# A change to a kernel

A Trainium2 kernel in Tile for eight cores. Each change is traced through the code before it is run; then its result is given, and at the end why.

## The reference

~~~python
import numpy as np
import jax
import jax.numpy as jnp
def _softmax(x, axis=-1):
    return jax.nn.softmax(x, axis=axis)
def _gelu(x):
    return jax.nn.gelu(x, approximate=True)
def _silu(x):
    return jax.nn.silu(x)
def _sigmoid(x):
    return jax.nn.sigmoid(x)
def _layernorm(x, axis=-1, eps=1e-05):
    m = jnp.mean(x, axis=axis, keepdims=True)
    v = jnp.var(x, axis=axis, keepdims=True)
    return (x - m) / jnp.sqrt(v + eps)
def _scatter_add(tgt, idx, src, axis=0):
    return tgt.at[idx].add(src)
def _segment_sum(src, seg, n):
    return jax.ops.segment_sum(src, seg, n)
kernel_name = 'mk_recurrent_d1_jaxref_r4_34a3f0'
def setup_float32(seed: int=0):
    np.random.seed(seed)
    _w = jnp.asarray
    def _L0_attn_setup():
        import jax, jax.numpy as jnp
        import numpy as np
        EPS = 1e-06
        def _l2_norm(t):
            inv = 1.0 / jnp.linalg.norm(t, ord=2, axis=-2)
            return t * inv[:, None, :]
        key = jax.random.key(0)
        ks = jax.random.split(key, 8)
        B, C, D = (16, 512, 256)
        s = 1.0 / np.sqrt(D)
        return {'x': jax.random.normal(ks[0], (B, C, D), dtype=jnp.float32), 'Wq': jax.random.normal(ks[1], (D, D), dtype=jnp.float32) * s, 'bq': jnp.zeros((D,), dtype=jnp.float32), 'Wk': jax.random.normal(ks[2], (D, D), dtype=jnp.float32) * s, 'bk': jnp.zeros((D,), dtype=jnp.float32), 'Wv': jax.random.normal(ks[3], (D, D), dtype=jnp.float32) * s, 'bv': jnp.zeros((D,), dtype=jnp.float32), 'gamma': jax.random.normal(ks[4], (1,), dtype=jnp.float32) * 0.1}
    _L0_attn_in = _L0_attn_setup()
    def _L0_ffn_setup():
        import jax, jax.numpy as jnp
        import numpy as np
        BLOCK = 16
        _GRID = jnp.array([0.0, 0.5, 1.0, 1.5, 2.0, 3.0, 4.0, 6.0], dtype=jnp.float32)
        _MID = jnp.array([0.25, 0.75, 1.25, 1.75, 2.5, 3.5, 5.0], dtype=jnp.float32)
        def fp4_quant_dequant(x):
            shape = x.shape
            xb = x.reshape(shape[:-1] + (shape[-1] // BLOCK, BLOCK))
            scale = jnp.max(jnp.abs(xb), axis=-1, keepdims=True) / 6.0
            scale = jnp.maximum(scale, jnp.float32(1e-12))
            xn = xb / scale
            idx = jnp.searchsorted(_MID, jnp.abs(xn))
            q = _GRID[idx] * jnp.sign(xn) * scale
            return q.reshape(shape)
        def fp4_linear(x, w):
            xq = fp4_quant_dequant(x)
            wq = fp4_quant_dequant(w)
            return jnp.einsum('bsk,nk->bsn', xq, wq)
        key = jax.random.key(0)
        k1, k2, k3, k4 = jax.random.split(key, 4)
        H, I = (256, 704)
        x = jax.random.normal(k1, (4, 1024, H), dtype=jnp.float32)
        w_gate = jax.random.normal(k2, (I, H), dtype=jnp.float32) * 0.02
        w_up = jax.random.normal(k3, (I, H), dtype=jnp.float32) * 0.02
        w_down = jax.random.normal(k4, (H, I), dtype=jnp.float32) * 0.02
        return {'x': x, 'w_gate': w_gate, 'w_up': w_up, 'w_down': w_down}
    _L0_ffn_in = _L0_ffn_setup()
    _d = {'L0_attn_x': _L0_attn_in['x'], 'L0_attn_Wq': _L0_attn_in['Wq'], 'L0_attn_bq': _L0_attn_in['bq'], 'L0_attn_Wk': _L0_attn_in['Wk'], 'L0_attn_bk': _L0_attn_in['bk'], 'L0_attn_Wv': _L0_attn_in['Wv'], 'L0_attn_bv': _L0_attn_in['bv'], 'L0_attn_gamma': _L0_attn_in['gamma'], 'L0_ffn_w_gate': _L0_ffn_in['w_gate'], 'L0_ffn_w_up': _L0_ffn_in['w_up'], 'L0_ffn_w_down': _L0_ffn_in['w_down']}
    _x0 = _d['L0_attn_x']
    _d['L0_attn_x'] = jax.random.normal(jax.random.fold_in(jax.random.key(0), 1), (4, 2048, 256), dtype=_x0.dtype)
    del _x0
    return _d
def reference_float32(L0_attn_x, L0_attn_Wq, L0_attn_bq, L0_attn_Wk, L0_attn_bk, L0_attn_Wv, L0_attn_bv, L0_attn_gamma, L0_ffn_w_gate, L0_ffn_w_up, L0_ffn_w_down):
    def _L0_attn_ref(x, Wq, bq, Wk, bk, Wv, bv, gamma):
        import jax, jax.numpy as jnp
        import numpy as np
        EPS = 1e-06
        def _l2_norm(t):
            inv = 1.0 / jnp.linalg.norm(t, ord=2, axis=-2)
            return t * inv[:, None, :]
        B, C, L = x.shape
        Q = x @ Wq.T + bq
        K = x @ Wk.T + bk
        V = x @ Wv.T + bv
        Q = jnp.transpose(_l2_norm(Q), (0, 2, 1))
        K = _l2_norm(K)
        tailor_sum = 1.0 / (L + jnp.einsum('bnc,bc->bn', Q, jnp.sum(K, axis=-1) + EPS))
        value_sum = jnp.sum(V, axis=-1)[:, :, None]
        matrix = jnp.einsum('bmn,bcn->bmc', K, V)
        matrix_sum = value_sum + jnp.einsum('bnm,bmc->bcn', Q, matrix)
        weight_value = matrix_sum * tailor_sum[:, None, :]
        return x + gamma * weight_value
    def _L0_ffn_ref(x, w_gate, w_up, w_down):
        import jax, jax.numpy as jnp
        import numpy as np
        BLOCK = 16
        _GRID = jnp.array([0.0, 0.5, 1.0, 1.5, 2.0, 3.0, 4.0, 6.0], dtype=jnp.float32)
        _MID = jnp.array([0.25, 0.75, 1.25, 1.75, 2.5, 3.5, 5.0], dtype=jnp.float32)
        def fp4_quant_dequant(x):
            shape = x.shape
            xb = x.reshape(shape[:-1] + (shape[-1] // BLOCK, BLOCK))
            scale = jnp.max(jnp.abs(xb), axis=-1, keepdims=True) / 6.0
            scale = jnp.maximum(scale, jnp.float32(1e-12))
            xn = xb / scale
            idx = jnp.searchsorted(_MID, jnp.abs(xn))
            q = _GRID[idx] * jnp.sign(xn) * scale
            return q.reshape(shape)
        def fp4_linear(x, w):
            xq = fp4_quant_dequant(x)
            wq = fp4_quant_dequant(w)
            return jnp.einsum('bsk,nk->bsn', xq, wq)
        gate = fp4_linear(x, w_gate)
        y = fp4_linear(x, w_up)
        h = jax.nn.silu(gate) * y
        return fp4_linear(h, w_down)
    x = L0_attn_x
    xn = _layernorm(x, axis=-1)
    s = _L0_attn_ref(xn, L0_attn_Wq, L0_attn_bq, L0_attn_Wk, L0_attn_bk, L0_attn_Wv, L0_attn_bv, L0_attn_gamma)
    g = _silu(_L0_ffn_ref(xn, L0_ffn_w_gate, L0_ffn_w_up, L0_ffn_w_down))
    x = x + s * g
    return x
_drawn_inputs = setup_float32
def setup_float32(seed=0):
    import zlib
    import numpy as np
    out = dict(_drawn_inputs(seed))
    spreads = {'L0_attn_bq': (0.0, 0.8), 'L0_attn_bk': (0.0, 0.8), 'L0_attn_bv': (0.0, 0.8)}
    factors = {'L0_attn_Wq': 8.0,
     'L0_attn_Wk': 8.0,
     'L0_attn_Wv': 8.0,
     'L0_ffn_w_gate': 3.967,
     'L0_ffn_w_up': 3.855,
     'L0_ffn_w_down': 3.838}
    for name, (base, spread) in spreads.items():
        noise = np.random.default_rng([zlib.crc32(name.encode()), seed]).standard_normal(out[name].shape)
        drawn = base * np.exp(spread * noise) if base else spread * noise
        out[name] = jnp.asarray(drawn.astype(out[name].dtype))
    for name, factor in factors.items():
        out[name] = (out[name] * factor).astype(out[name].dtype)
    return out
def setup_inputs():
    return {k: jnp.asarray(v).astype(jnp.bfloat16) for k, v in setup_float32(0).items()}
def reference(**inputs):
    out = reference_float32(**{k: v.astype(jnp.float32) for k, v in inputs.items()})
    return jax.tree.map(lambda v: v.astype(jnp.bfloat16), out)
~~~

## The kernel

This version passes the check below.

~~~python
import concourse.bass as bass
from concourse import mybir
from concourse.masks import make_identity
from concourse.libnrt import PhysicalAddress, get_dma_mask_from_physical, logical_to_physical_core_id
BF = mybir.dt.bfloat16
F16 = mybir.dt.float16
F32 = mybir.dt.float32
U16 = mybir.dt.uint16
A = mybir.AluOpType
AF = mybir.ActivationFunctionType
X = mybir.AxisListType.X
ENG = mybir.EngineType
P = 128
NT = 8
D = 256
NI = 704
SH = 2.0 ** 14
HS = 2.0 ** -4
CTOK = 2048.0
def input_shard_spec():
    return {
        "L0_attn_x": (("core_a", "core_b"), "hbm", None),
        "L0_ffn_w_gate": ("core_a", None),
        "L0_ffn_w_up": ("core_a", None),
        "L0_ffn_w_down": (("core_a", "core_b", "hbm"), None),
    }
def _phys(arm, rank):
    base = arm.logical - arm.logical % 8
    return PhysicalAddress.from_phys(
        logical_to_physical_core_id(base + rank, arm.node_id_4, trn_type="TRN2"))
def _mask(src, dst):
    return get_dma_mask_from_physical(src.phys, dst.phys)
def kernel(tc, ins, outs):
    nc = tc.nc
    V, S, G, T = nc.vector, nc.scalar, nc.gpsimd, nc.tensor
    out = outs[0]
    pieces = [[0, 1], [2, 3], [4, 5], [6], [7]]
    x = ins["L0_attn_x"][0].rearrange("(p t) d -> p t d", p=P)
    ov = out[:, :, :].rearrange("b (h p t) d -> p (b h) (t d)", h=2, p=P)
    with (
        tc.sbuf_pool(name="sb", bufs=1) as sb,
        tc.sbuf_pool(name="wk", bufs=3) as wk,
        tc.psum_pool(name="ps", bufs=1) as ps,
    ):
        xs = [sb.tile([P, 2, D], BF, name=f"xs{g}") for g in range(4)]
        for g in range(4):
            nc.sync.dma_start(out=xs[g][:], in_=x[:, 2 * g:2 * g + 2, :])
        pid = nc.scalar.partition_id()
        wraw = sb.tile([88, 2, D], BF, name="wraw")
        joff = nc.scalar.snap((pid % 4) * 4)
        for k, nm in enumerate(("L0_ffn_w_gate", "L0_ffn_w_up")):
            src = ins[nm].rearrange("(b j) k -> b j k", j=16)[:, bass.ds(joff, 4), :]
            nc.scalar.dma_start(out=wraw[:, k, :], in_=src)
        wdraw = sb.tile([64, 22, 16], BF, name="wdraw")
        for h in range(2):
            nc.scalar.dma_start(out=wdraw[32 * h:32 * h + 32, :, :],
                                in_=ins["L0_ffn_w_down"][:, 352 * h:352 * h + 352].rearrange("n (b j) -> n b j", j=16))
        wqk = sb.tile([P, 2, 2, D], BF, name="wqk")
        for k, nm in enumerate(("L0_attn_Wq", "L0_attn_Wk")):
            nc.sync.dma_start(out=wqk[:, k, :, :], in_=ins[nm].rearrange("(c p) d -> p c d", p=P))
        wv = sb.tile([P, 2, D + 1], BF, name="wv")
        nc.sync.dma_start(out=wv[:, :, 0:D], in_=ins["L0_attn_Wv"].rearrange("(c p) d -> p c d", p=P))
        brow = sb.tile([1, 3 * D], BF, name="brow")
        for k, nm in enumerate(("L0_attn_bq", "L0_attn_bk", "L0_attn_bv")):
            nc.sync.dma_start(out=brow[:, k * D:(k + 1) * D], in_=ins[nm][None, :])
        gam = sb.tile([P, 1], BF, name="gam")
        nc.sync.dma_start(out=gam[:], in_=ins["L0_attn_gamma"][None, :].to_broadcast((P, 1)))
        id32 = sb.tile([P, P], F32, name="id32")
        make_identity(nc, id32[:])
        idh = sb.tile([P, P], F16, name="idh")
        idb = sb.tile([P, P], BF, name="idb")
        V.tensor_copy(idh[:], id32[:])
        V.tensor_copy(idb[:], id32[:])
        oneb = sb.tile([P, P], BF, name="oneb")
        G.memset(oneb[:], 1.0)
        oneh = sb.tile([P, P], F16, name="oneh")
        G.memset(oneh[:], 1.0)
        mhalf = sb.tile([P, 4], F32, name="mhalf")
        G.memset(mhalf[:], -0.5)
        cnt = sb.tile([1, 1], BF, name="cnt")
        G.memset(cnt[:], CTOK)
        def fp4_scale(sc, rv, mx, floor, sh=SH):
            V.tensor_scalar(out=sc, in0=mx, scalar1=sh / 6.0, scalar2=floor * sh, op0=A.mult, op1=A.max)
            V.reciprocal(rv, sc)
        def tie_down(rv):
            V.tensor_scalar(out=rv, in0=rv, scalar1=1.0 - 2.0 ** -14, scalar2=None, op0=A.mult)
        def fp4_round(z):
            zu = z.bitcast(U16)
            V.tensor_scalar(out=zu, in0=zu, scalar1=255.0, scalar2=None, op0=A.add)
            V.tensor_scalar(out=zu, in0=zu, scalar1=0xFE00, scalar2=None, op0=A.bitwise_and)
        def fp4_round32(y, z, t, n):
            hi = z.bitcast(U16).rearrange("p (n two) -> p n two", two=2)[:, :, 1]
            V.tensor_scalar(out=t.bitcast(U16), in0=hi, scalar1=0x7F80, scalar2=None, op0=A.bitwise_and)
            V.tensor_scalar(out=t, in0=t, scalar1=1.0, scalar2=96.0, op0=A.max, op1=A.mult)
            V.tensor_tensor(out=y, in0=z, in1=t, op=A.add)
            V.tensor_tensor(out=y, in0=y, in1=t, op=A.subtract)
        wgu_m = sb.tile([P, 4, 88], F16, name="wgu_m")
        wgu = sb.tile([P, 8, 4, 88], F16, name="wgu")
        wd_m = sb.tile([P, 6, 32], BF, name="wd_m")
        wd = sb.tile([P, 8, 6, 32], BF, name="wd")
        S_m = sb.tile([P, 3 * D], BF, name="S_m")
        S_r = sb.tile([P, 3 * D], BF, name="S_r")
        rc = [sb.tile([P, 7, len(pc) * D], BF, name=f"rc{i}") for i, pc in enumerate(pieces)]
        ot = [sb.tile([P, len(pc), D], BF, name=f"ot{i}") for i, pc in enumerate(pieces)]
        with tc.collective(
            replica_groups=[list(range(8))],
            shared_outs=[wgu[:], wd[:], S_r[:]] + [r[:] for r in rc],
            sems=3 + len(pieces),
        ) as cc:
            wmx = sb.tile([88, 2, 16], F32, name="wmx")
            wsc = sb.tile([88, 2, 16], F32, name="wsc")
            wrv = sb.tile([88, 2, 16], F32, name="wrv")
            V.tensor_reduce(out=wmx[:], in_=wraw[:].rearrange("p g (b j) -> p g b j", j=16), op=A.max, axis=X,
                            apply_absolute_value=True)
            fp4_scale(wsc[:], wrv[:], wmx[:], 1e-12, 1.0)
            tie_down(wrv[:])
            wz = sb.tile([88, 2, 16, 16], F32, name="wz")
            wy = sb.tile([88, 2, 16, 16], BF, name="wy")
            wt_ = sb.tile([88, 512], BF, name="wt_")
            V.tensor_tensor(out=wz[:], in0=wraw[:].rearrange("p g (b j) -> p g j b", j=16),
                            in1=wrv[:, :, None, :].to_broadcast((88, 2, 16, 16)), op=A.mult)
            fp4_round32(wy[:].rearrange("p g j b -> p (g j b)"), wz[:].rearrange("p g j b -> p (g j b)"), wt_[:], 512)
            wq_ = sb.tile([88, 2, 16, 16], F16, name="wq_")
            V.tensor_tensor(out=wq_[:], in0=wy[:], in1=wsc[:, :, None, :].to_broadcast((88, 2, 16, 16)), op=A.mult)
            wtp = ps.tile([P, 4, 88], F16, name="wtp", tag="tr", bufs=2)
            wqf = wq_[:].rearrange("p g j b -> p (g j b)")
            for hc in range(2):
                for k in range(2):
                    o = k * D + hc * P
                    T.transpose(wtp[:, hc * 2 + k, :], wqf[:, o:o + P], idh[:88, :88])
            S.activation(wgu_m[:].rearrange("p c (j b) -> p c j b", j=4),
                         wtp[:].rearrange("p c (b j) -> p c j b", j=4), AF.Copy)
            inc_w = cc.remote_dma_broadcast_einops(
                wgu[:].rearrange("p r c f -> p r (c f)"), wgu_m[:].rearrange("p c f -> p (c f)"),
                remote_sem=cc.sems[0], repeat="R p f -> S p R f")
            cc.wait_inc(cc.sems[0], inc_w, acquire=[wgu[:]])
            xn = [sb.tile([P, 2, D], F16, name=f"xn{g}") for g in range(4)]
            xf = [sb.tile([P, 2, D], F32, name=f"xf{g}") for g in range(4)]
            xT = sb.tile([P, NT, 4, P], F16, name="xT")
            Sp = ps.tile([P, 2, D], F32, name="Sp", tag="o")
            up_ = ps.tile([P, D], F32, name="u_p", tag="at")
            def ln(g):
                st = wk.tile([P, 2, 6], F32, name="st")
                mv = wk.tile([P, 2, 2], F32, name="mv")
                for t in range(2):
                    V.bn_stats(st[:, t, :], xs[g][:, t, :])
                    V.bn_aggr(mv[:, t, :], st[:, t, :])
                ve = wk.tile([P, 2], F32, name="ve")
                rs = wk.tile([P, 2], F32, name="rs")
                nb = wk.tile([P, 2], F32, name="nb")
                G.tensor_scalar(out=ve[:], in0=mv[:, :, 1], scalar1=1e-5, scalar2=None, op0=A.add)
                G.tensor_tensor(out=rs[:], in0=ve[:], in1=mhalf[:, 0:2], op=A.pow)
                V.scalar_tensor_tensor(out=nb[:], in0=mv[:, :, 0], scalar=-1.0, in1=rs[:], op0=A.mult, op1=A.mult)
                for t in range(2):
                    S.activation(xf[g][:, t, :], xs[g][:, t, :], AF.Identity, scale=rs[:, t:t + 1], bias=nb[:, t:t + 1])
                S.activation(xn[g][:], xf[g][:], AF.Copy)
                for t in range(2):
                    tt = 2 * g + t
                    for c in range(2):
                        T.matmul(Sp[:, c, :], lhsT=xn[g][:, t, c * P:(c + 1) * P], rhs=xn[g][:, t, :],
                                 start=(tt == 0), stop=(tt == NT - 1), skip_group_check=True)
                    T.matmul(up_[:], lhsT=oneh[:], rhs=xn[g][:, t, :], start=(tt == 0), stop=(tt == NT - 1))
            def xquant(g):
                xmx = wk.tile([P, 2, 16], F32, name="xmx")
                xsc = wk.tile([P, 2, 16], F32, name="xsc")
                xsh = wk.tile([P, 2, 16], F16, name="xsh")
                xrv = wk.tile([P, 2, 16], F32, name="xrv")
                V.tensor_reduce(out=xmx[:], in_=xf[g][:].rearrange("p t (b j) -> p t b j", j=16), op=A.max, axis=X,
                                apply_absolute_value=True)
                fp4_scale(xsc[:], xrv[:], xmx[:], 1e-12, 1.0)
                G.tensor_copy(xsh[:], xsc[:])
                xz = wk.tile([P, 2, 16, 16], F32, name="xz")
                xy = wk.tile([P, 2, 16, 16], BF, name="xy")
                xt_ = wk.tile([P, 512], BF, name="xt_")
                for t in range(2):
                    G.tensor_tensor(out=xz[:, t], in0=xf[g][:, t, :].rearrange("p (b j) -> p j b", j=16),
                                    in1=xrv[:, t, None, :].to_broadcast((P, 16, 16)), op=A.mult)
                fp4_round32(xy[:].rearrange("p t j b -> p (t j b)"), xz[:].rearrange("p t j b -> p (t j b)"), xt_[:], 512)
                xq = wk.tile([P, 2, 16, 16], F16, name="xq")
                V.tensor_tensor(out=xq[:], in0=xy[:], in1=xsh[:, :, None, :].to_broadcast((P, 2, 16, 16)), op=A.mult)
                for t in range(2):
                    xp = ps.tile([P, 4, P], F16, name="xp", tag="tr", bufs=2)
                    xqf = xq[:, t].rearrange("p j b -> p (j b)")
                    for c in range(2):
                        T.transpose(xp[:, 2 + c, :], xqf[:, c * P:(c + 1) * P], idh[:])
                    for c in range(2):
                        T.transpose(xp[:, c, :], xn[g][:, t, c * P:(c + 1) * P], idh[:])
                    S.activation(xT[:, 2 * g + t], xp[:], AF.Copy)
            def exchange():
                for arm in tc.SwitchCoreId([ENG.Pool], n=128):
                    peer = _phys(arm, (arm.logical % 8) ^ 1)
                    m = _mask(arm.pa, peer)
                    assert bin(m).count("1") == 16
                    cc.remote_dma(S_r[:], S_m[:], remote_sem=cc.sems[2], pid=peer.pnc, routing_id=peer.rid, dma_engine_mask=m)
                cc.wait_inc(cc.sems[2], 16, acquire=[S_r[:]])
            def down_weights():
                dmx = sb.tile([64, 22], F32, name="dmx")
                dsc = sb.tile([64, 22], F32, name="dsc")
                drv = sb.tile([64, 22], F32, name="drv")
                V.tensor_reduce(out=dmx[:], in_=wdraw[:], op=A.max, axis=X, apply_absolute_value=True)
                fp4_scale(dsc[:], drv[:], dmx[:], 1e-12, 1.0)
                tie_down(drv[:])
                dz = sb.tile([64, 16, 22], F32, name="dz")
                dy = sb.tile([64, 16, 22], BF, name="dy")
                dt_ = sb.tile([64, 352], BF, name="dt_")
                V.tensor_tensor(out=dz[:], in0=wdraw[:].rearrange("p b j -> p j b"),
                                in1=drv[:, None, :].to_broadcast((64, 16, 22)), op=A.mult)
                fp4_round32(dy[:].rearrange("p j b -> p (j b)"), dz[:].rearrange("p j b -> p (j b)"), dt_[:], 352)
                dq = sb.tile([64, 352], BF, name="dq")
                V.tensor_tensor(out=dq[:].rearrange("p (j b) -> p j b", j=16), in0=dy[:],
                                in1=dsc[:, None, :].to_broadcast((64, 16, 22)), op=A.mult)
                dtp = ps.tile([P, 3, 64], BF, name="dtp", tag="tr", bufs=2)
                for c in range(3):
                    n = min(P, 352 - c * P)
                    T.transpose(dtp[:n, c, :], dq[:, c * P:c * P + n], idb[:64, :64])
                G.memset(wd_m[:], 0.0)
                wdv = wd_m[:].rearrange("p (h c) n -> p h c n", h=2)
                S.activation(wdv[:, :, 0:2, :], dtp[:, 0:2, :].rearrange("p c (h n) -> p h c n", h=2), AF.Copy)
                S.activation(wdv[:96, :, 2, :], dtp[:96, 2, :].rearrange("p (h n) -> p h n", h=2), AF.Copy)
                inc_d = cc.remote_dma_broadcast_einops(
                    wd[:].rearrange("p r c n -> p r (c n)"), wd_m[:].rearrange("p c n -> p (c n)"),
                    remote_sem=cc.sems[1], repeat="R p f -> S p R f")
                cc.wait_inc(cc.sems[1], inc_d, acquire=[wd[:]])
            WS = sb.tile([P, D + 1], F32, name="WS")
            wT = sb.tile([P, 2, 2 * D], BF, name="wT")
            A16 = sb.tile([P, 2, D], F16, name="A16")
            crow = sb.tile([1, D], F16, name="crow")
            def attn_prep():
                for dc in range(2):
                    wp = ps.tile([P, 4, P], BF, name="wp", tag="tr", bufs=2)
                    for k in range(2):
                        for c in range(2):
                            T.transpose(wp[:, 2 * k + c, :], wqk[:, k, c, dc * P:(dc + 1) * P], idb[:])
                    S.activation(wT[:, dc, :], wp[:].rearrange("p a b -> p (a b)"), AF.Copy)
                bvc = ps.tile([P, 2], F32, name="bvc", tag="at")
                for c in range(2):
                    T.matmul(bvc[:, c:c + 1], lhsT=brow[:, 512 + c * P:512 + (c + 1) * P], rhs=oneb[0:1, 0:1], start=True, stop=True)
                V.tensor_copy(wv[:, :, D:D + 1], bvc[:, :, None])
                wsp = ps.tile([P, D + 1], F32, name="wsp", tag="at")
                for c in range(2):
                    T.matmul(wsp[:], lhsT=oneb[:], rhs=wv[:, c, :], start=(c == 0), stop=(c == 1))
                S.activation(WS[:], wsp[:], AF.Copy)
            def attention():
                Sb = sb.tile([P, 3, D], BF, name="Sb")
                V.tensor_tensor(out=Sb[:].rearrange("p c d -> p (c d)"), in0=S_m[:], in1=S_r[:], op=A.add)
                urow = Sb[0:1, 2, :]
                ucp = ps.tile([P, 2], F32, name="ucp", tag="at")
                for c in range(2):
                    T.matmul(ucp[:, c:c + 1], lhsT=urow[:, c * P:(c + 1) * P], rhs=oneb[0:1, 0:1], start=True, stop=True)
                uc = sb.tile([P, 2], BF, name="uc")
                V.tensor_copy(uc[:], ucp[:])
                vp = ps.tile([1, 2 * D], F32, name="vp", tag="at")
                for c in range(2):
                    T.matmul(vp[:], lhsT=uc[:, c:c + 1], rhs=wT[:, c, :], start=(c == 0), stop=False)
                T.matmul(vp[:], lhsT=cnt[:], rhs=brow[:, 0:512], start=False, stop=True)
                vrow = sb.tile([1, 2 * D], BF, name="vrow")
                S.activation(vrow[:], vp[:], AF.Copy)
                bvr = sb.tile([1, 2 * D], BF, name="bvr")
                V.tensor_tensor(out=bvr[:], in0=vrow[:], in1=brow[:, 0:512], op=A.mult)
                Tq = sb.tile([P, 2, 2 * D], BF, name="Tq")
                TW = sb.tile([P, 2, 2 * D], BF, name="TW")
                for c in range(2):
                    tp = ps.tile([P, 2 * D], F32, name="tp", tag="at")
                    for e in range(2):
                        T.matmul(tp[:], lhsT=Sb[:, e, c * P:(c + 1) * P], rhs=wT[:, e, :], start=(e == 0), stop=False)
                    T.matmul(tp[:], lhsT=urow[:, c * P:(c + 1) * P], rhs=brow[:, 0:512], start=False, stop=True)
                    S.activation(Tq[:, c, :], tp[:], AF.Copy)
                    V.tensor_tensor(out=TW[:, c, :], in0=Tq[:, c, :], in1=wT[:, c, :], op=A.mult)
                n2p = ps.tile([P, 8], F32, name="n2p", tag="at")
                for a in range(4):
                    sl = slice(a * P, (a + 1) * P)
                    for c in range(2):
                        T.matmul(n2p[:, a:a + 1], lhsT=TW[:, c, sl], rhs=oneb[:, 0:1], start=(c == 0), stop=False)
                    T.matmul(n2p[:, a:a + 1], lhsT=bvr[:, sl], rhs=oneb[0:1, 0:1], start=False, stop=True)
                for a in range(2):
                    T.matmul(n2p[:, 4 + a:5 + a], lhsT=vrow[:, a * P:(a + 1) * P], rhs=oneb[0:1, 0:1], start=True, stop=True)
                n2 = sb.tile([P, 6], F32, name="n2")
                V.tensor_copy(n2[:], n2p[:, 0:6])
                rn = sb.tile([P, 4], F32, name="rn")
                G.tensor_tensor(out=rn[:], in0=n2[:, 0:4], in1=mhalf[:], op=A.pow)
                Gs = sb.tile([P, 2, D], BF, name="Gs")
                for c in range(2):
                    gp = ps.tile([P, D], F32, name="gp", tag="at")
                    for e in range(2):
                        T.matmul(gp[:], lhsT=wT[:, e, D + c * P:D + (c + 1) * P], rhs=Tq[:, e, 0:D], start=(e == 0), stop=False)
                    T.matmul(gp[:], lhsT=brow[:, D + c * P:D + (c + 1) * P], rhs=vrow[:, 0:D], start=False, stop=True)
                    S.activation(Gs[:, c, :], gp[:], AF.Copy)
                wvE = sb.tile([P, 2, D + 2], BF, name="wvE")
                for c in range(2):
                    V.tensor_scalar(out=wvE[:, c, 0:D + 1], in0=wv[:, c, :], scalar1=rn[:, 2 + c:3 + c], scalar2=None, op0=A.mult)
                    V.tensor_copy(wvE[:, c, D + 1:D + 2], rn[:, 2 + c:3 + c])
                AT = sb.tile([P, 2, D + 1], F16, name="AT")
                for c in range(2):
                    pt = ps.tile([P, D + 2], F32, name="pt", tag="at")
                    for e in range(2):
                        T.matmul(pt[:], lhsT=Gs[:, e, c * P:(c + 1) * P], rhs=wvE[:, e, :], start=(e == 0), stop=(e == 1))
                    rq = rn[:, c:c + 1]
                    den = wk.tile([P, 1], F32, name="den")
                    V.scalar_tensor_tensor(out=den[:], in0=n2[:, 4 + c:5 + c], scalar=1e-6, in1=pt[:, D + 1:D + 2], op0=A.mult, op1=A.add)
                    V.tensor_scalar(out=den[:], in0=den[:], scalar1=rq, scalar2=float(D), op0=A.mult, op1=A.add)
                    tg = wk.tile([P, 1], F32, name="tg")
                    V.reciprocal(tg[:], den[:])
                    V.tensor_tensor(out=tg[:], in0=tg[:], in1=gam[:], op=A.mult)
                    at_ = wk.tile([P, D + 1], F32, name="at_")
                    V.scalar_tensor_tensor(out=at_[:], in0=pt[:, 0:D + 1], scalar=rq, in1=WS[:], op0=A.mult, op1=A.add)
                    V.tensor_scalar(out=AT[:, c, :], in0=at_[:], scalar1=tg[:], scalar2=None, op0=A.mult)
                ap_ = ps.tile([P, 2, D], F16, name="ap_", tag="at")
                for dc in range(2):
                    for c in range(2):
                        T.transpose(ap_[:, dc, c * P:(c + 1) * P], AT[:, c, dc * P:(dc + 1) * P], idh[:])
                for dc in range(2):
                    V.tensor_tensor(out=A16[:, dc, dc * P:(dc + 1) * P], in0=ap_[:, dc, dc * P:(dc + 1) * P], in1=idh[:], op=A.add)
                    V.tensor_copy(A16[:, dc, (1 - dc) * P:(2 - dc) * P], ap_[:, dc, (1 - dc) * P:(2 - dc) * P])
                cp = ps.tile([1, D], F16, name="cp", tag="at")
                for c in range(2):
                    T.transpose(cp[:, c * P:(c + 1) * P], AT[:, c, D:D + 1], idh[:])
                V.tensor_copy(crow[:], cp[:])
            def ffn(pc):
                n = len(pc)
                sg = wk.tile([P, 2 * n, 352], F16, name="sg", tag="sg")
                uh = wk.tile([P, 2 * n, 352], F16, name="uh", tag="uh")
                for k, tt in enumerate(pc):
                    for e in range(2):
                        dst = ps.tile([P, 2, 512], F32, name="gt" if e == 0 else "ut", tag="gate" if e == 0 else "up")
                        for h in range(2):
                            for hc in range(2):
                                T.matmul(dst[:, h, 0:352], lhsT=xT[:, tt, 2 + hc, :],
                                         rhs=wgu[:, 4 * h:4 * h + 4, 2 * hc + e, :], start=(hc == 0), stop=(hc == 1))
                        if e == 0:
                            S.activation(sg[:, 2 * k:2 * k + 2, :], dst[:, :, 0:352], AF.Silu)
                        else:
                            S.activation(uh[:, 2 * k:2 * k + 2, :], dst[:, :, 0:352], AF.Copy, scale=HS)
                h_ = wk.tile([P, 2 * n, 16, 22], F16, name="h_", tag="h_")
                V.tensor_tensor(out=h_[:].rearrange("p h j b -> p (h j b)"), in0=sg[:].rearrange("p h i -> p (h i)"),
                                in1=uh[:].rearrange("p h i -> p (h i)"), op=A.mult)
                ha = wk.tile([P, 2 * n, 16, 22], F16, name="ha", tag="ha")
                S.activation(ha[:], h_[:], AF.Abs)
                for w in (8, 4, 2):
                    V.tensor_tensor(out=ha[:, :, 0:w, :], in0=ha[:, :, 0:w, :], in1=ha[:, :, w:2 * w, :], op=A.max)
                hmx = wk.tile([P, 2 * n, 22], F32, name="hmx", tag="hmx")
                hsc = wk.tile([P, 2 * n, 22], F32, name="hsc", tag="hsc")
                hsb = wk.tile([P, 2 * n, 22], BF, name="hsb", tag="hsb")
                hrv = wk.tile([P, 2 * n, 22], F32, name="hrv", tag="hrv")
                V.tensor_tensor(out=hmx[:], in0=ha[:, :, 0, :], in1=ha[:, :, 1, :], op=A.max)
                fp4_scale(hsc[:], hrv[:], hmx[:], 1e-12 * HS)
                G.tensor_copy(hsb[:], hsc[:])
                hz = wk.tile([P, 2 * n, 16, 22], F16, name="hz", tag="hz")
                for k in range(n):
                    r = slice(2 * k, 2 * k + 2)
                    G.tensor_tensor(out=hz[:, r], in0=h_[:, r], in1=hrv[:, r, None, :].to_broadcast((P, 2, 16, 22)), op=A.mult)
                fp4_round(hz[:].rearrange("p h j b -> p (h j b)"))
                hq = wk.tile([P, 2 * n, 352], BF, name="hq", tag="hq")
                V.tensor_tensor(out=hq[:].rearrange("p h (j b) -> p h j b", j=16), in0=hz[:],
                                in1=hsb[:, :, None, :].to_broadcast((P, 2 * n, 16, 22)), op=A.mult)
                res = []
                for k in range(n):
                    tp = ps.tile([P, 2, 3, P], BF, name="htp", tag="tr", bufs=2)
                    for h in range(2):
                        for c in range(3):
                            w = min(P, 352 - c * P)
                            T.transpose(tp[:w, h, c, :], hq[:, 2 * k + h, c * P:c * P + w], idb[:])
                    hT = wk.tile([P, 2, 3, P], BF, name="hT", bufs=6)
                    S.activation(hT[:, :, 0:2, :], tp[:, :, 0:2, :], AF.Copy)
                    S.activation(hT[:96, :, 2, :], tp[:96, :, 2, :], AF.Copy)
                    res.append(hT)
                return res
            def fin(i, hTs):
                pc = pieces[i]
                for k, tt in enumerate(pc):
                    hT = hTs[k]
                    o = ps.tile([P, 2, D], F32, name="o", tag="o")
                    for h in range(2):
                        for c in range(3):
                            n = min(P, 352 - c * P)
                            T.matmul(o[:, 0, :], lhsT=hT[:n, h, c, :], rhs=wd[:n, :, 3 * h + c, :],
                                     start=(h == 0 and c == 0), stop=(h == 1 and c == 2))
                    for c in range(2):
                        T.matmul(o[:, 1, :], lhsT=xT[:, tt, c, :], rhs=A16[:, c, :], start=(c == 0), stop=False)
                    T.matmul(o[:, 1, :], lhsT=oneh[0:1, :], rhs=crow[:], start=False, stop=True)
                    gg = wk.tile([P, D], F32, name="gg")
                    S.activation(gg[:], o[:, 0, :], AF.Silu, scale=1.0 / HS)
                    sg_ = wk.tile([P, D], F32, name="sg_")
                    V.tensor_tensor(out=sg_[:], in0=o[:, 1, :], in1=gg[:], op=A.mult)
                    G.tensor_tensor(out=ot[i][:, k, :], in0=sg_[:], in1=xs[tt // 2][:, tt % 2, :], op=A.add)
                sem = cc.sems[3 + i]
                c0, c1 = pc[0] * D, (pc[-1] + 1) * D
                of = ot[i][:].rearrange("p t d -> p (t d)")
                for arm in tc.SwitchCoreId([ENG.Pool, ENG.SP], n=128):
                    rank = arm.logical % 8
                    root = _phys(arm, 0)
                    if rank == 0:
                        tot = sum(bin(_mask(_phys(arm, q), root)).count("1") for q in range(1, 8))
                        cc.wait_inc(sem, tot, acquire=[rc[i][:]])
                        nc.sync.dma_start(out=ov[:, 0, c0:c1], in_=of)
                        nc.sync.dma_start(out=ov[:, 1:8, c0:c1], in_=rc[i][:])
                    else:
                        cc.remote_dma(rc[i][:, rank - 1, :], of, remote_sem=sem, pid=root.pnc,
                                      routing_id=root.rid, dma_engine_mask=_mask(arm.pa, root))
            for g in range(4):
                ln(g)
            S.activation(S_m[:, 0:512], Sp[:].rearrange("p c d -> p (c d)"), AF.Copy)
            S.activation(S_m[:, 512:768], up_[:], AF.Copy)
            exchange()
            for g in range(4):
                xquant(g)
            down_weights()
            attn_prep()
            attention()
            q = {0: ffn(pieces[0])}
            for i in range(len(pieces)):
                if i + 1 < len(pieces):
                    q[i + 1] = ffn(pieces[i + 1])
                fin(i, q[i])
~~~

## The check

Each version is built for the chip and then run in the instruction-level simulator with its race detector on. The run must end, and the outputs must be finite and agree with the reference within bounds. A version can fail by a data race, a semaphore race, a deadlock, NaN or inf, wrong values, a read of memory that it has not written, or a refusal by the build. The simulator fills memory that was never written with NaN and refuses most reads of bytes that still belong to an earlier tile. Tile gives a tile its slot at its first write; tiles of one tag take their slots in the order in which the code first writes them, while other ready work may be reordered; a deadlock over slots is found when the kernel is built.

## Change 1, to the kernel above

~~~diff
--- before.py
+++ after.py
@@ -15,6 +15,8 @@
 D = 256
 NI = 704
 SH = 2.0 ** 14
+BX = 3.25e-4
+BW = 2.7e-4
 HS = 2.0 ** -4
 CTOK = 2048.0
 def input_shard_spec():
@@ -79,21 +81,16 @@
         G.memset(mhalf[:], -0.5)
         cnt = sb.tile([1, 1], BF, name="cnt")
         G.memset(cnt[:], CTOK)
-        def fp4_scale(sc, rv, mx, floor, sh=SH):
-            V.tensor_scalar(out=sc, in0=mx, scalar1=sh / 6.0, scalar2=floor * sh, op0=A.mult, op1=A.max)
+        def fp4_scale(sc, rv, mx, floor, bias):
+            k = SH / (1.0 + bias)
+            V.tensor_scalar(out=sc, in0=mx, scalar1=k / 6.0, scalar2=floor * k, op0=A.mult, op1=A.max)
             V.reciprocal(rv, sc)
-        def tie_down(rv):
-            V.tensor_scalar(out=rv, in0=rv, scalar1=1.0 - 2.0 ** -14, scalar2=None, op0=A.mult)
         def fp4_round(z):
             zu = z.bitcast(U16)
             V.tensor_scalar(out=zu, in0=zu, scalar1=255.0, scalar2=None, op0=A.add)
             V.tensor_scalar(out=zu, in0=zu, scalar1=0xFE00, scalar2=None, op0=A.bitwise_and)
-        def fp4_round32(y, z, t, n):
-            hi = z.bitcast(U16).rearrange("p (n two) -> p n two", two=2)[:, :, 1]
-            V.tensor_scalar(out=t.bitcast(U16), in0=hi, scalar1=0x7F80, scalar2=None, op0=A.bitwise_and)
-            V.tensor_scalar(out=t, in0=t, scalar1=1.0, scalar2=96.0, op0=A.max, op1=A.mult)
-            V.tensor_tensor(out=y, in0=z, in1=t, op=A.add)
-            V.tensor_tensor(out=y, in0=y, in1=t, op=A.subtract)
+        def unbias(dst, sc, bias):
+            G.tensor_scalar(out=dst, in0=sc, scalar1=1.0 + bias, scalar2=None, op0=A.mult)
         wgu_m = sb.tile([P, 4, 88], F16, name="wgu_m")
         wgu = sb.tile([P, 8, 4, 88], F16, name="wgu")
         wd_m = sb.tile([P, 6, 32], BF, name="wd_m")
@@ -112,16 +109,15 @@
             wrv = sb.tile([88, 2, 16], F32, name="wrv")
             V.tensor_reduce(out=wmx[:], in_=wraw[:].rearrange("p g (b j) -> p g b j", j=16), op=A.max, axis=X,
                             apply_absolute_value=True)
-            fp4_scale(wsc[:], wrv[:], wmx[:], 1e-12, 1.0)
-            tie_down(wrv[:])
-            wz = sb.tile([88, 2, 16, 16], F32, name="wz")
-            wy = sb.tile([88, 2, 16, 16], BF, name="wy")
-            wt_ = sb.tile([88, 512], BF, name="wt_")
+            fp4_scale(wsc[:], wrv[:], wmx[:], 1e-12, BW)
+            wsu = sb.tile([88, 2, 16], F32, name="wsu")
+            unbias(wsu[:], wsc[:], BW)
+            wz = sb.tile([88, 2, 16, 16], F16, name="wz")
             V.tensor_tensor(out=wz[:], in0=wraw[:].rearrange("p g (b j) -> p g j b", j=16),
                             in1=wrv[:, :, None, :].to_broadcast((88, 2, 16, 16)), op=A.mult)
-            fp4_round32(wy[:].rearrange("p g j b -> p (g j b)"), wz[:].rearrange("p g j b -> p (g j b)"), wt_[:], 512)
+            fp4_round(wz[:].rearrange("p g j b -> p (g j b)"))
             wq_ = sb.tile([88, 2, 16, 16], F16, name="wq_")
-            V.tensor_tensor(out=wq_[:], in0=wy[:], in1=wsc[:, :, None, :].to_broadcast((88, 2, 16, 16)), op=A.mult)
+            V.tensor_tensor(out=wq_[:], in0=wz[:], in1=wsu[:, :, None, :].to_broadcast((88, 2, 16, 16)), op=A.mult)
             wtp = ps.tile([P, 4, 88], F16, name="wtp", tag="tr", bufs=2)
             wqf = wq_[:].rearrange("p g j b -> p (g j b)")
             for hc in range(2):
@@ -137,8 +133,7 @@
             xn = [sb.tile([P, 2, D], F16, name=f"xn{g}") for g in range(4)]
             xf = [sb.tile([P, 2, D], F32, name=f"xf{g}") for g in range(4)]
             xT = sb.tile([P, NT, 4, P], F16, name="xT")
-            Sp = ps.tile([P, 2, D], F32, name="Sp", tag="o")
-            up_ = ps.tile([P, D], F32, name="u_p", tag="at")
+            Sp = ps.tile([P, 2, D], F32, name="Sp", tag="do")
             def ln(g):
                 st = wk.tile([P, 2, 6], F32, name="st")
                 mv = wk.tile([P, 2, 2], F32, name="mv")
@@ -147,12 +142,11 @@
                     V.bn_aggr(mv[:, t, :], st[:, t, :])
                 ve = wk.tile([P, 2], F32, name="ve")
                 rs = wk.tile([P, 2], F32, name="rs")
-                nb = wk.tile([P, 2], F32, name="nb")
                 G.tensor_scalar(out=ve[:], in0=mv[:, :, 1], scalar1=1e-5, scalar2=None, op0=A.add)
                 G.tensor_tensor(out=rs[:], in0=ve[:], in1=mhalf[:, 0:2], op=A.pow)
-                V.scalar_tensor_tensor(out=nb[:], in0=mv[:, :, 0], scalar=-1.0, in1=rs[:], op0=A.mult, op1=A.mult)
                 for t in range(2):
-                    S.activation(xf[g][:, t, :], xs[g][:, t, :], AF.Identity, scale=rs[:, t:t + 1], bias=nb[:, t:t + 1])
+                    G.tensor_scalar(out=xf[g][:, t, :], in0=xs[g][:, t, :], scalar1=mv[:, t, 0:1], scalar2=rs[:, t:t + 1],
+                                    op0=A.subtract, op1=A.mult)
                 S.activation(xn[g][:], xf[g][:], AF.Copy)
                 for t in range(2):
                     tt = 2 * g + t
@@ -167,17 +161,15 @@
                 xrv = wk.tile([P, 2, 16], F32, name="xrv")
                 V.tensor_reduce(out=xmx[:], in_=xf[g][:].rearrange("p t (b j) -> p t b j", j=16), op=A.max, axis=X,
                                 apply_absolute_value=True)
-                fp4_scale(xsc[:], xrv[:], xmx[:], 1e-12, 1.0)
-                G.tensor_copy(xsh[:], xsc[:])
-                xz = wk.tile([P, 2, 16, 16], F32, name="xz")
-                xy = wk.tile([P, 2, 16, 16], BF, name="xy")
-                xt_ = wk.tile([P, 512], BF, name="xt_")
+                fp4_scale(xsc[:], xrv[:], xmx[:], 1e-12, BX)
+                unbias(xsh[:], xsc[:], BX)
+                xz = wk.tile([P, 2, 16, 16], F16, name="xz")
                 for t in range(2):
                     G.tensor_tensor(out=xz[:, t], in0=xf[g][:, t, :].rearrange("p (b j) -> p j b", j=16),
                                     in1=xrv[:, t, None, :].to_broadcast((P, 16, 16)), op=A.mult)
-                fp4_round32(xy[:].rearrange("p t j b -> p (t j b)"), xz[:].rearrange("p t j b -> p (t j b)"), xt_[:], 512)
+                fp4_round(xz[:].rearrange("p t j b -> p (t j b)"))
                 xq = wk.tile([P, 2, 16, 16], F16, name="xq")
-                V.tensor_tensor(out=xq[:], in0=xy[:], in1=xsh[:, :, None, :].to_broadcast((P, 2, 16, 16)), op=A.mult)
+                V.tensor_tensor(out=xq[:], in0=xz[:], in1=xsh[:, :, None, :].to_broadcast((P, 2, 16, 16)), op=A.mult)
                 for t in range(2):
                     xp = ps.tile([P, 4, P], F16, name="xp", tag="tr", bufs=2)
                     xqf = xq[:, t].rearrange("p j b -> p (j b)")
@@ -198,18 +190,17 @@
                 dsc = sb.tile([64, 22], F32, name="dsc")
                 drv = sb.tile([64, 22], F32, name="drv")
                 V.tensor_reduce(out=dmx[:], in_=wdraw[:], op=A.max, axis=X, apply_absolute_value=True)
-                fp4_scale(dsc[:], drv[:], dmx[:], 1e-12, 1.0)
-                tie_down(drv[:])
-                dz = sb.tile([64, 16, 22], F32, name="dz")
-                dy = sb.tile([64, 16, 22], BF, name="dy")
-                dt_ = sb.tile([64, 352], BF, name="dt_")
+                fp4_scale(dsc[:], drv[:], dmx[:], 1e-12, BW)
+                dsu = sb.tile([64, 22], F32, name="dsu")
+                unbias(dsu[:], dsc[:], BW)
+                dz = sb.tile([64, 16, 22], F16, name="dz")
                 V.tensor_tensor(out=dz[:], in0=wdraw[:].rearrange("p b j -> p j b"),
                                 in1=drv[:, None, :].to_broadcast((64, 16, 22)), op=A.mult)
-                fp4_round32(dy[:].rearrange("p j b -> p (j b)"), dz[:].rearrange("p j b -> p (j b)"), dt_[:], 352)
+                fp4_round(dz[:].rearrange("p j b -> p (j b)"))
                 dq = sb.tile([64, 352], BF, name="dq")
-                V.tensor_tensor(out=dq[:].rearrange("p (j b) -> p j b", j=16), in0=dy[:],
-                                in1=dsc[:, None, :].to_broadcast((64, 16, 22)), op=A.mult)
-                dtp = ps.tile([P, 3, 64], BF, name="dtp", tag="tr", bufs=2)
+                V.tensor_tensor(out=dq[:].rearrange("p (j b) -> p j b", j=16), in0=dz[:],
+                                in1=dsu[:, None, :].to_broadcast((64, 16, 22)), op=A.mult)
+                dtp = ps.tile([P, 3, 64], BF, name="dtp", tag="do")
                 for c in range(3):
                     n = min(P, 352 - c * P)
                     T.transpose(dtp[:n, c, :], dq[:, c * P:c * P + n], idb[:64, :64])
@@ -227,7 +218,7 @@
             crow = sb.tile([1, D], F16, name="crow")
             def attn_prep():
                 for dc in range(2):
-                    wp = ps.tile([P, 4, P], BF, name="wp", tag="tr", bufs=2)
+                    wp = ps.tile([P, 4, P], BF, name="wp", tag="at")
                     for k in range(2):
                         for c in range(2):
                             T.transpose(wp[:, 2 * k + c, :], wqk[:, k, c, dc * P:(dc + 1) * P], idb[:])
@@ -342,8 +333,8 @@
                 hsb = wk.tile([P, 2 * n, 22], BF, name="hsb", tag="hsb")
                 hrv = wk.tile([P, 2 * n, 22], F32, name="hrv", tag="hrv")
                 V.tensor_tensor(out=hmx[:], in0=ha[:, :, 0, :], in1=ha[:, :, 1, :], op=A.max)
-                fp4_scale(hsc[:], hrv[:], hmx[:], 1e-12 * HS)
-                G.tensor_copy(hsb[:], hsc[:])
+                fp4_scale(hsc[:], hrv[:], hmx[:], 1e-12 * HS, BX)
+                unbias(hsb[:], hsc[:], BX)
                 hz = wk.tile([P, 2 * n, 16, 22], F16, name="hz", tag="hz")
                 for k in range(n):
                     r = slice(2 * k, 2 * k + 2)
@@ -366,22 +357,25 @@
                 return res
             def fin(i, hTs):
                 pc = pieces[i]
-                for k, tt in enumerate(pc):
-                    hT = hTs[k]
-                    o = ps.tile([P, 2, D], F32, name="o", tag="o")
+                n = len(pc)
+                do = ps.tile([P, n, D], F32, name="do", tag="do")
+                for k in range(n):
                     for h in range(2):
                         for c in range(3):
-                            n = min(P, 352 - c * P)
-                            T.matmul(o[:, 0, :], lhsT=hT[:n, h, c, :], rhs=wd[:n, :, 3 * h + c, :],
+                            w = min(P, 352 - c * P)
+                            T.matmul(do[:, k, :], lhsT=hTs[k][:w, h, c, :], rhs=wd[:w, :, 3 * h + c, :],
                                      start=(h == 0 and c == 0), stop=(h == 1 and c == 2))
-                    for c in range(2):
-                        T.matmul(o[:, 1, :], lhsT=xT[:, tt, c, :], rhs=A16[:, c, :], start=(c == 0), stop=False)
-                    T.matmul(o[:, 1, :], lhsT=oneh[0:1, :], rhs=crow[:], start=False, stop=True)
-                    gg = wk.tile([P, D], F32, name="gg")
-                    S.activation(gg[:], o[:, 0, :], AF.Silu, scale=1.0 / HS)
-                    sg_ = wk.tile([P, D], F32, name="sg_")
-                    V.tensor_tensor(out=sg_[:], in0=o[:, 1, :], in1=gg[:], op=A.mult)
-                    G.tensor_tensor(out=ot[i][:, k, :], in0=sg_[:], in1=xs[tt // 2][:, tt % 2, :], op=A.add)
+                so = ps.tile([P, n, D], F32, name="so", tag="at")
+                for k, tt in enumerate(pc):
+                    for c in range(2):
+                        T.matmul(so[:, k, :], lhsT=xT[:, tt, c, :], rhs=A16[:, c, :], start=(c == 0), stop=False)
+                    T.matmul(so[:, k, :], lhsT=oneh[0:1, :], rhs=crow[:], start=False, stop=True)
+                gg = wk.tile([P, n, D], F32, name="gg", tag="gg")
+                S.activation(gg[:], do[:], AF.Silu, scale=1.0 / HS)
+                sg_ = wk.tile([P, n, D], F32, name="sg_", tag="sg_")
+                V.tensor_tensor(out=sg_[:], in0=so[:], in1=gg[:], op=A.mult)
+                t0 = pc[0]
+                G.tensor_tensor(out=ot[i][:], in0=sg_[:], in1=xs[t0 // 2][:, t0 % 2:t0 % 2 + n, :], op=A.add)
                 sem = cc.sems[3 + i]
                 c0, c1 = pc[0] * D, (pc[-1] + 1) * D
                 of = ot[i][:].rearrange("p t d -> p (t d)")
@@ -396,6 +390,8 @@
                     else:
                         cc.remote_dma(rc[i][:, rank - 1, :], of, remote_sem=sem, pid=root.pnc,
                                       routing_id=root.rid, dma_engine_mask=_mask(arm.pa, root))
+            attn_prep()
+            up_ = ps.tile([P, D], F32, name="u_p", tag="at")
             for g in range(4):
                 ln(g)
             S.activation(S_m[:, 0:512], Sp[:].rearrange("p c d -> p (c d)"), AF.Copy)
@@ -404,7 +400,6 @@
             for g in range(4):
                 xquant(g)
             down_weights()
-            attn_prep()
             attention()
             q = {0: ffn(pieces[0])}
             for i in range(len(pieces)):
~~~

### Trace

1. Hunks in order.
 - Constants `BX`, `BW` are added.
 - `fp4_scale` takes `bias` and always uses `SH/(1+bias)`. `tie_down` and `fp4_round32` go; `unbias` (GpSimd) comes.
 - Gate/up weights: `wsu` is new, `wz` becomes F16, `wy` and `wt_` go.
 - `Sp` moves to PSUM tag `do`; `up_` is no longer created there.
 - `ln`: `nb` goes, and GpSimd forms `xf` from `mv` and `rs`.
 - `xquant`: `xz` is F16, `xy` and `xt_` go, and `xsh` is written by `unbias`.
 - `down_weights`: `dsu` is new, `dz` is F16, `dtp` moves from `tr` to `do`.
 - `attn_prep`: `wp` moves from `tr` to `at`.
 - `ffn`: bias `BX`, with `hsb` by `unbias`.
 - `fin`: `o` splits into `do` (tag `do`) and `so` (tag `at`); `gg`, `sg_` and the last add work on whole pieces.
 - Tail: `attn_prep()` and then `up_` now come before the `ln` loop.

2. Names. The callers of `fp4_scale` are `wsc`, `xsc`, `dsc` and `hsc`, and each now passes a bias. The three users of `fp4_round32` and the two of `tie_down` are all converted. `ln` reads `up_` from the enclosing scope; `up_ = ps.tile(...)` stands before the `for g in range(4): ln(g)` call, so the name is bound when the body runs.

3. PSUM banks. `tr` holds 2. `do` holds 1, since its largest tile is [P,2,256] F32 = 2048 B. `at` holds 1: `so` and `tp` are 2048 B and `wp` is 4·128·2 = 1024 B. `gate` and `up` hold [P,2,512] F32 = 4096 B, 2 banks each. The sum is 2+1+1+2+2 = 8, exactly the eight banks. Each matmul output is 256 fp32 in `do` or `so`, inside one bank.

4. Does the one-slot tag `at` close a cycle? First writes go `wp`, `wp`, `bvc`, `wsp`, `u_p`, `ucp`, ..., `cp`, `so`. Each `wp` is freed by its `wT` copy, `bvc` by the copy to `wv`, and `wsp` by `S.activation(WS...)`. These need only loads, `idb` and `oneb`, nothing from `ln`. `u_p` lives through eight matmuls and is freed by the copy to `S_m[:, 512:768]`; `ucp` needs `S_m` anyway. `so` of piece 0 follows `cp`, freed by the copy to `crow`. Each later `so` waits for the previous `sg_` multiply, which needs `gg` from the previous `do`. No edge points back.

5. Tag `do`: `Sp`, `dtp`, then `do` for pieces 0 to 4. `Sp` is freed by the `S_m[:, 0:512]` copy, and `dtp` by the two copies to `wd_m`. The first `do` needs `wd`, hence `wd_m`, hence those copies. Piece 2 waits for the Silu of piece 1. The order is acyclic. Tag `tr` now holds only `wtp`, eight `xp` and the `htp` tiles, each copied out promptly.

6. Do the accumulation groups in `do` disturb each other? For piece 0, k=0 runs six matmuls, start at h=0,c=0 and stop at h=1,c=2; then k=1 starts in columns 256..511. The Trainium skill's PSUM page says a starting matmul clears the written-bits of the whole bank without touching data. After k=0's sixth matmul its sum is complete, so in code order the clear does no harm. Could the second start slip ahead? Both `hT` tiles come from an `ffn` one piece earlier and k=0 comes first in code; the same-bank TensorE pair has queue order. `so` is alike, with three matmuls per group. Pieces 3 and 4 have one group each. `Sp` has two groups opened at tt=0 in one bank, but the diff alters only its tag.

7. GpSimd in `ln`: `in0` is BF [P,256] in SBUF, the two pointer scalars `mv[:, t, 0:1]` and `rs[:, t:t + 1]` are both F32 [P,1], and the output is F32 SBUF. No PSUM operand appears, so the ban on GpSimd there is kept. The result is (x − mean)·rs, equal to the old scale and bias. `mv` is written by `bn_aggr` and `rs` by the pow before it. Each `xf[g]` half is covered for t=0 and 1 before the Copy to `xn`.

8. Does the 16-bit rounding give the fp4 grid? The quotient is q·2^-14(1+bias). In F16 bits, 0.5 is 0x200, 1 is 0x400, 1.5 is 0x600, 2 is 0x800, 3 is 0xA00, 4 is 0xC00 and 6 is 0xE00: every grid value is a multiple of 0x200. Adding 255 and masking 0xFE00 sends a midpoint 0x100 to 0x1FF, then 0, which is downward as `searchsorted` does. The sign bit survives: 0x8E00+255 stays below 65536. The maximum 6(1+bias) lands at 0xE00 or a step above and masks to 6.

9. Exact ties occur in bf16 weights. Crossing upward needs an excess of half an F16 step: 2^-11/1.75 = 2.79e-4 at 1.75 and 3.5, 3.9e-4 at 1.25, 2.5 and 5, 6.5e-4 at 0.75 and 1.95e-3 at 0.25. `BW` = 2.7e-4 is below all of them; the slack, 9e-6, exceeds fp32 rounding of the reciprocal. Ties go down. Off-tie ratios near 3.5/6 differ by at least about 1/(7·255) = 5.6e-4, so they stay right. A few weights just above 0.25 can fall to 0; these are small and rare.

10. For activations `BX` = 3.25e-4 lies between 2.79e-4 and 3.9e-4, so thresholds shift by well under 1e-4 relative at the larger midpoints and 1.6e-3 at 0.25. Flips touch roughly one element in ten thousand. The `h` path rounded this way before with no compensation, so its error falls.

11. Scales: `wsu` = mx·SH/6, times q·2^-14 gives q·mx/6, so the bias cancels. `xsh` is F16; mx near 5.5 gives about 15000, below 65504. The F16 products `wq_` and `xq` return to ordinary sizes. The floor 1e-12·2^14 leaves finite reciprocals in F32.

12. `fin` shapes. Pieces [0,1], [2,3], [4,5] read `xs[g][:, 0:2]`; [6] reads `xs[3][:, 0:1]` and [7] `xs[3][:, 1:2]`, matching `ot[i]`. The VectorE multiply has one PSUM input, `so`. K rows `[:w]` are 128, 128 and 96, matching the rows written in `hT` and `wd`. The remote writes and semaphores are untouched.

13. Space: `gg` and `sg_` add 1 KiB × 3 each; `xz`, `xy` and `xt_` save 9 KiB and the weight tiles more. SBUF use shrinks.

14. Weighing: the riskiest new accesses are the shared one-bank tags `at` and `do`, closed by the copies to `WS`, `S_m`, `wd_m` and `crow` before each next tenant. The remaining doubt is the rounding near 0.25. The forecast is that the version passes.

Verdict before the run: it passes the check (chance of passing: 84 in 100).

### Result

The version passed the check.

## Why change 1 passed

A near version gave wrong values:

~~~text
AssertionError: relative error 2.504171e-02 > 2e-2
assert 0.025041707647777918 < 0.02
~~~

From that version to this one (the hunks that bear on the fault; 6 others are left out):

~~~diff
--- before.py
+++ after.py
@@ -16,4 +16,6 @@
 NI = 704
 SH = 2.0 ** 14
+BX = 3.25e-4
+BW = 2.7e-4
 HS = 2.0 ** -4
 CTOK = 2048.0
@@ -80,19 +82,14 @@
         cnt = sb.tile([1, 1], BF, name="cnt")
         G.memset(cnt[:], CTOK)
-        def fp4_scale(sc, rv, mx, floor, sh=SH):
-            V.tensor_scalar(out=sc, in0=mx, scalar1=sh / 6.0, scalar2=floor * sh, op0=A.mult, op1=A.max)
+        def fp4_scale(sc, rv, mx, floor, bias):
+            k = SH / (1.0 + bias)
+            V.tensor_scalar(out=sc, in0=mx, scalar1=k / 6.0, scalar2=floor * k, op0=A.mult, op1=A.max)
             V.reciprocal(rv, sc)
-        def tie_down(rv):
-            V.tensor_scalar(out=rv, in0=rv, scalar1=1.0 - 2.0 ** -14, scalar2=None, op0=A.mult)
         def fp4_round(z):
             zu = z.bitcast(U16)
             V.tensor_scalar(out=zu, in0=zu, scalar1=255.0, scalar2=None, op0=A.add)
             V.tensor_scalar(out=zu, in0=zu, scalar1=0xFE00, scalar2=None, op0=A.bitwise_and)
-        def fp4_round32(y, z, t, n):
-            hi = z.bitcast(U16).rearrange("p (n two) -> p n two", two=2)[:, :, 1]
-            V.tensor_scalar(out=t.bitcast(U16), in0=hi, scalar1=0x7F80, scalar2=None, op0=A.bitwise_and)
-            V.tensor_scalar(out=t, in0=t, scalar1=1.0, scalar2=96.0, op0=A.max, op1=A.mult)
-            V.tensor_tensor(out=y, in0=z, in1=t, op=A.add)
-            V.tensor_tensor(out=y, in0=y, in1=t, op=A.subtract)
+        def unbias(dst, sc, bias):
+            G.tensor_scalar(out=dst, in0=sc, scalar1=1.0 + bias, scalar2=None, op0=A.mult)
         wgu_m = sb.tile([P, 4, 88], F16, name="wgu_m")
         wgu = sb.tile([P, 8, 4, 88], F16, name="wgu")
@@ -136,7 +132,7 @@
             cc.wait_inc(cc.sems[0], inc_w, acquire=[wgu[:]])
             xn = [sb.tile([P, 2, D], F16, name=f"xn{g}") for g in range(4)]
+            xf = [sb.tile([P, 2, D], F32, name=f"xf{g}") for g in range(4)]
             xT = sb.tile([P, NT, 4, P], F16, name="xT")
-            Sp = ps.tile([P, 2, D], F32, name="Sp", tag="o")
-            up_ = ps.tile([P, D], F32, name="u_p", tag="at")
+            Sp = ps.tile([P, 2, D], F32, name="Sp", tag="do")
             def ln(g):
                 st = wk.tile([P, 2, 6], F32, name="st")
@@ -147,10 +143,10 @@
                 ve = wk.tile([P, 2], F32, name="ve")
                 rs = wk.tile([P, 2], F32, name="rs")
-                nb = wk.tile([P, 2], F32, name="nb")
                 G.tensor_scalar(out=ve[:], in0=mv[:, :, 1], scalar1=1e-5, scalar2=None, op0=A.add)
                 G.tensor_tensor(out=rs[:], in0=ve[:], in1=mhalf[:, 0:2], op=A.pow)
-                V.scalar_tensor_tensor(out=nb[:], in0=mv[:, :, 0], scalar=-1.0, in1=rs[:], op0=A.mult, op1=A.mult)
                 for t in range(2):
-                    S.activation(xn[g][:, t, :], xs[g][:, t, :], AF.Identity, scale=rs[:, t:t + 1], bias=nb[:, t:t + 1])
+                    G.tensor_scalar(out=xf[g][:, t, :], in0=xs[g][:, t, :], scalar1=mv[:, t, 0:1], scalar2=rs[:, t:t + 1],
+                                    op0=A.subtract, op1=A.mult)
+                S.activation(xn[g][:], xf[g][:], AF.Copy)
                 for t in range(2):
                     tt = 2 * g + t
@@ -164,11 +160,11 @@
                 xsh = wk.tile([P, 2, 16], F16, name="xsh")
                 xrv = wk.tile([P, 2, 16], F32, name="xrv")
-                V.tensor_reduce(out=xmx[:], in_=xn[g][:].rearrange("p t (b j) -> p t b j", j=16), op=A.max, axis=X,
+                V.tensor_reduce(out=xmx[:], in_=xf[g][:].rearrange("p t (b j) -> p t b j", j=16), op=A.max, axis=X,
                                 apply_absolute_value=True)
-                fp4_scale(xsc[:], xrv[:], xmx[:], 1e-12)
-                G.tensor_copy(xsh[:], xsc[:])
+                fp4_scale(xsc[:], xrv[:], xmx[:], 1e-12, BX)
+                unbias(xsh[:], xsc[:], BX)
                 xz = wk.tile([P, 2, 16, 16], F16, name="xz")
                 for t in range(2):
-                    G.tensor_tensor(out=xz[:, t], in0=xn[g][:, t, :].rearrange("p (b j) -> p j b", j=16),
+                    G.tensor_tensor(out=xz[:, t], in0=xf[g][:, t, :].rearrange("p (b j) -> p j b", j=16),
                                     in1=xrv[:, t, None, :].to_broadcast((P, 16, 16)), op=A.mult)
                 fp4_round(xz[:].rearrange("p t j b -> p (t j b)"))
@@ -339,6 +334,6 @@
                 hrv = wk.tile([P, 2 * n, 22], F32, name="hrv", tag="hrv")
                 V.tensor_tensor(out=hmx[:], in0=ha[:, :, 0, :], in1=ha[:, :, 1, :], op=A.max)
-                fp4_scale(hsc[:], hrv[:], hmx[:], 1e-12 * HS)
-                G.tensor_copy(hsb[:], hsc[:])
+                fp4_scale(hsc[:], hrv[:], hmx[:], 1e-12 * HS, BX)
+                unbias(hsb[:], hsc[:], BX)
                 hz = wk.tile([P, 2 * n, 16, 22], F16, name="hz", tag="hz")
                 for k in range(n):
~~~

The easiest place to break is the fp4 rounding of the normalized input. The reference quantizes fp32 `xn`. Its thresholds must be kept, since a flipped code moves a value by a whole grid step.

`fp4_round` drops the low nine bits of a float16 quotient after adding 255. A value therefore goes up only when it exceeds a midpoint by half a float16 step: relative 2.79e-4 at 1.75 and 3.5, 3.9e-4 at 1.25, 2.5 and 5. `BX = 3.25e-4` inside `fp4_scale` lies between these. The leftover shift is about 5e-5 to 7e-5 at those midpoints, and `unbias` restores the scale. The quotient starts from `xf[g]`, float32.

The near version took both the block maximum and the quotient from `xn[g]`, already rounded to float16 (up to 2^-11, or 4.9e-4), and called `fp4_scale(xsc[:], xrv[:], xmx[:], 1e-12)` with no compensation. Its message, `relative error 2.504171e-02 > 2e-2`, is a modest miss, as scattered wrong codes would give. The uncompensated `h` path also stood in the passing kernel; there `xf` with `fp4_round32` took the input codes from a float32 quotient, whose thresholds carry no float16 shift.

Which of source precision, `BX` on the input and `BX` on `h` suffices alone was not run. The rule comes from the code's arithmetic; the message gives only the error and the bound.

On a chip. No chip run of this version is shown, and a pass in the simulator leaves that open.

The trace in hindsight. The forecast was right. Steps 8 to 10 decided it: the bit patterns of the grid, the crossing excesses 2.79e-4 and 3.9e-4, and `BX` between them all recount correctly, as do the weight spacing 5.6e-4 and the slack 9e-6. Step 10's flip rate, "roughly one element in ten thousand", rested on an estimate, not a count. Step 7 treated the float32 `xf` as a coverage matter and did not note that the quantizer depends on its precision. Step 14 ranked the one-bank tags as the riskiest access and left the rounding as the remaining doubt; the near run shows that rounding was the sharper risk. The pass settles that doubt for these inputs and bounds.

To carry over. When a change quantizes through a 16-bit quotient, compute the relative shift of every rounding threshold, check the compensation against it, and check that the value and its block maximum come from the unrounded source.
